# A change to a kernel

A Trainium2 kernel in raw Bass. Each change is traced through the code before it is run; then its result is given, and at the end why.

## The inputs

The reference program's inputs, by name, type and shape:

~~~text
x: float32 [2048, 128]
adj: int32 [2048, 2048]
L0_gnn_W_heads: float32 [8, 128, 128]
L0_gnn_a1: float32 [8, 128]
L0_gnn_a2: float32 [8, 128]
L0_gnn_W_out: float32 [1024, 128]
L0_gnn_b_out: float32 [128]
L1_gnn_W: float32 [128, 128]
L1_gnn_r: float32 [256, 1]
L2_gnn_W: float32 [128, 128]
L2_gnn_a: float32 [256, 1]
L3_gnn_W: float32 [128, 128]
L3_gnn_a: float32 [256, 1]
~~~

## The kernel

This version passes the check below. Parts that the changes do not touch are left out, as marked.

~~~python
import concourse.bass as bass
from concourse import mybir
from contextlib import ExitStack
def gat_stack(nc, x, adj_t, w0, w0_t, a0, w_out, b_out, w1_t, w1, r1, w2, w2_t, av2, w3, w3_t, av3, out):
    fp32, bf16, i32 = mybir.dt.float32, mybir.dt.bfloat16, mybir.dt.int32
    ALU, ACT, AX = mybir.AluOpType, mybir.ActivationFunctionType, mybir.AxisListType
    N, D = x.shape
    H = w0.shape[0]
    P = 128
    NT = N // P
    CH = N // 2
    NK = CH // P
    VW = D + 1
    RING = 8
    PER_BANK = 512 // VW
    NB = -(-NK // PER_BANK)
    STAGE = 5
    OUT_AT, DEN_AT = 10, 7
    Q = 32
# ... lines 20 to 27 stand in the diff
    ctx = ExitStack()
    with ctx:
        def sb(name, shape, dt=fp32):
            return ctx.enter_context(nc.sbuf_tensor(name, shape, dt))
        def sem(name):
            return ctx.enter_context(nc.semaphore(name))
        adjT = sb("adjT", [P, NT, N], bf16)
        stage = sb("stage", [P, STAGE, CH], i32)
        probs = sb("probs", [P, RING, CH])
        rho = sb("rho", [P, N])
        rho_rows = sb("rho_rows", [H, N])
        V = sb("V", [P, NT, VW])
        X = sb("X", [P, NT, D])
        hT = sb("hT", [P, N])
        rows = sb("rows", [P, 2, NK, D])
        xn = sb("xn", [P, NK, D])
        fill = sb("fill", [P, NK, D])
# ... lines 45 to 50 stand in the diff
        a0_sb = sb("a0_sb", [P, H, 2])
        aL_sb = sb("aL_sb", [P, 3, 2])
        wa0 = sb("wa0", [P, 2, H])
# ... lines 54 to 58 left out
        ident = sb("ident", [P, P])
        stats = sb("stats", [P, NT, 6])
        mv = sb("mv", [P, NT, 2])
        nwt = sb("nwt", [P, 4, NT])
        seed = sb("seed", [P, NT], i32)
        hsum = sb("hsum", [P, 4])
        hmean = sb("hmean", [P, 2])
        cmax = sb("cmax", [P, H])
        s2_col = sb("s2_col", [P, NT])
        c_row = sb("c_row", [H, 1])
        c_rep = sb("c_rep", [P, H])
        d_all = sb("d_all", [P, H, NT])
        t_all = sb("t_all", [P, H, NT])
        v_all = sb("v_all", [P, H, NT])
        t_now = sb("t_now", [P, NT])
        v_now = sb("v_now", [P, NT])
        den = sb("den", [P, 4, NK])
        empty = sb("empty", [P, 2, NK])
        rho_dram = nc.dram_tensor("rho_dram", (H, N), fp32, kind="Internal").ap()
        acc = ctx.enter_context(nc.psum_tensor("acc", [P, 2, NB, 512], fp32))
# ... lines 79 to 94 stand in the diff
        wa_ready = sem("wa_ready")
        dve_step = sem("dve_step")
# ... lines 97 to 99 left out
        rstd_ready = sem("rstd_ready")
        norm_dve = sem("norm_dve")
        norm_act = sem("norm_act")
        hT_psum = sem("hT_psum")
        hT_ready = sem("hT_ready")
        s2_psum = sem("s2_psum")
        cmax_ready = sem("cmax_ready")
        cmaxT_psum = sem("cmaxT_psum")
        c_row_ready = sem("c_row_ready")
        c_psum = sem("c_psum")
        d_ready = sem("d_ready")
        tv_ready = sem("tv_ready")
        s1_psum = sem("s1_psum")
        r_ready = sem("r_ready")
        rho_ready = sem("rho_ready")
# ... lines 115 to 120 left out
        wh_psum = sem("wh_psum")
        wh_copied = sem("wh_copied")
        s1_copied = sem("s1_copied")
        v_ready = sem("v_ready")
        probs_ready = sem("probs_ready")
# ... lines 126 to 128 left out
        rows_ready = sem("rows_ready")
# ... lines 130 to 137 left out
        block = ctx.enter_context(nc.Block())
        x_v = x.rearrange("(t p) d -> p t d", p=P)
# ... lines 140 to 152 stand in the diff
                c, j = n // NT, n % NT
                if n >= STAGE:
                    sp.wait_ge(adj_ready, n - STAGE + 1)
                sp.dma_start(stage[:, n % STAGE, :], adj_t[j * P:(j + 1) * P, c * CH:(c + 1) * CH]).then_inc(adj_in[n % STAGE], 16)
            sp.wait_ge(x_written, 10)
            sp.dma_start(out_v[:, 0:NK, :], X[:, 0:NK, :]).then_inc(out_done, 16)
            sp.wait_ge(x_written, 12)
            sp.dma_start(out_v[:, NK:NT, :], X[:, NK:NT, :]).then_inc(out_done, 16)
            sp.wait_ge(out_done, 32)
        @block.gpsimd
        def _(pool):
            nc.gpsimd.memset(ident[:, :], 0.0).then_inc(ident_zero, 1)
# ... lines 165 to 170 stand in the diff
                pool.dma_start(WLt[:, l, :], w).then_inc(w_in, 16)
            for l, a in enumerate((r1, av2, av3)):
                pool.dma_start(aL_sb[:, l, :], a).then_inc(w_in, 16)
            pool.dma_start(bias_rep[:, :], b_out.rearrange("(o d) -> o d", o=1).to_broadcast([P, D])).then_inc(w_in, 16)
            pool.dma_start(Wout[:, :, :], w_out.rearrange("(h d) o -> d h o", h=H)).then_inc(w_in, 16)
            def load_rho(h, c):
                pool.dma_start(rho[:, c * CH:(c + 1) * CH],
                               rho_dram[bass.ds(h, 1), c * CH:(c + 1) * CH].to_broadcast([P, CH])).then_inc(rho_in[c], 16)
            for i, c in enumerate((1, 0)):
                pool.wait_ge(rho_ready, 2 * i + 4)
                pool.dma_start(rho_dram[:, c * CH:(c + 1) * CH], rho_rows[:, c * CH:(c + 1) * CH]).then_inc(rho_stored, 16)
# ... lines 182 to 184 left out
            with pool.Fori(0, H - 1) as h:
                for c in range(2):
                    pool.wait_ge(probs_ready, h * (2 * NT) + (c + 1) * NT)
                    load_rho(h + 1, c)
        @block.tensor
# ... lines 190 to 219 stand in the diff
                    last = nc.tensor.matmul(group(c, k), hT[:, at:at + P], w, start=True, stop=True)
                last.then_inc(s2_psum, 1)
            def s1(k, wa_s1, bank):
                nc.tensor.matmul(bank[0:wa_s1.shape[1], :], wa_s1, hT[:, k * 512:(k + 1) * 512],
                                 start=True, stop=True).then_inc(s1_psum, 1)
            def project(q, g, w, before=None):
                if g >= 2:
                    pe.wait_ge(v_ready, q * 4 + g - 1)
                elif before is not None:
                    pe.wait_ge(x_added, before + g)
                for k in range(4):
                    j = 4 * g + k
# ... lines 232 to 244 stand in the diff
                s1(0, wa_s1, side[:, 0, :])
                s1(1, wa_s1, side[:, 1, :])
            def keep_warm(count, where):
                for k in range(count):
                    nc.tensor.matmul(where, ident[:, :], ident[:, :], start=True, stop=True)
            def late_scores(n, wa_s1, w):
# ... lines 251 to 255 left out
                s1(3, wa_s1, side[:, 1, :])
            def rest_of_wh(q, w):
# ... lines 258 to 263 stand in the diff
                    last = nc.tensor.matmul(side[:, k, 0:cols], hmean[:, 1:2].to_broadcast([P, P]),
                                            w[:, k * cols:(k + 1) * cols], start=True, stop=True)
                last.then_inc(meanw_psum, 1)
            def unit(u, c, q, asides=(), later=None):
                if later is not None:
                    pe.wait_ge(wh_copied, 2 * later)
# ... lines 270 to 279 stand in the diff
                    last.then_inc(summed, 1)
                    for at, work in asides:
                        if at == j:
                            work()
# ... lines 284 to 303 left out
            pe.wait_ge(ident_ready, 1)
# ... lines 305 to 311 stand in the diff
                pe.wait_ge(w_in, 11 * 16)
                pe.wait_ge(meanw_ready, 1)
                for l in range(3):
                    last = nc.tensor.matmul(side[:, 0, 2 * l:2 * l + 2], WLt[:, l, :], aL_sb[:, l, :], start=True, stop=True)
                last.then_inc(waL_psum, 1)
# ... lines 317 to 342 stand in the diff
                    (11, lambda: project(h + 1, 0, w, before=4 * h + 2)),
                    (12, lambda: project(h + 1, 1, w, before=4 * h + 2)),
# ... lines 345 to 348 left out
            wa1 = wa_now[:, 0:1].to_broadcast([P, P])
# ... lines 350 to 374 left out
        def _(act):
            def cast(n0, n1):
                for n in range(n0, n1):
                    c, j = n // NT, n % NT
# ... lines 379 to 406 stand in the diff
                v_out = v_all[:, :, :] if heads > 1 else v_now[:, :]
# ... lines 408 to 432 stand in the diff
                    m = min(PER_BANK, NK - b * PER_BANK)
                    last = nc.scalar.activation(V[:, c * NK + b * PER_BANK:c * NK + b * PER_BANK + m, :],
                                                acc[:, c, b, 0:m * VW].rearrange("p (k v) -> p k v", k=m), ACT.Copy)
                last.then_inc(wh_copied, 1)
            def copy_early(n):
                copy_wh(n, 0)
                for k in range(2):
                    act.wait_ge(s1_psum, n * 4 + k + 3)
                    nc.scalar.activation(rho[:, k * 512:(k + 1) * 512], side[:, k, :], ACT.Copy).then_inc(s1_copied, 1)
# ... lines 442 to 473 left out
            def copy_transposed(u):
                for b in range(2):
                    act.wait_ge(hpT_psum, b + 1)
                    nc.scalar.activation(hpT[:, 4 * b:4 * b + 4, :], side[:, b, :].rearrange("p (k i) -> p k i", k=4),
                                         ACT.Copy).then_inc(hpT_ready, 1)
            def finish(u, c):
                act.wait_ge(rden_ready, u + 1)
# ... lines 481 to 500 stand in the diff
            cast(24, 2 * NT)
            with act.Fori(0, H - 1) as h:
# ... lines 503 to 509 stand in the diff
            finish(2 * H - 2, 0)
# ... lines 511 to 515 left out
            def start_layer(n, tv):
                relu_transposed(n, 1)
                copy_wh(n, 1)
                factors(n, 1)
                rho_exp(n * 4 + 2, 0, 1)
                act.wait_ge(wh_copied, 2 * n)
# ... lines 522 to 534 stand in the diff
                nonlinear(2 * l + U2, ACT.Exp)
# ... lines 536 to 539 left out
        def _(dve):
            steps = [0]
            base = [0]
            def link(ins):
# ... lines 544 to 558 stand in the diff
                nc.vector.memset(nwt[:, 2, first:end], 0.0)
                for k in range(first, end):
                    last = nc.vector.bn_aggr(mv[:, k, :], stats[:, k, :])
                link(last)
                y, v, s, m = (nwt[:, i, first:end] for i in range(4))
                link(nc.vector.tensor_scalar(v, mv[:, first:end, 1], EPS, None, ALU.add))
                link(nc.vector.tensor_scalar(seed[:, first:end], v.bitcast(i32), -0.5, 1597463007.0, ALU.mult, ALU.add))
                g = seed[:, first:end].bitcast(fp32)
                for it in range(3):
                    link(nc.vector.scalar_tensor_tensor(s, g, -0.5, g, ALU.mult, ALU.mult))
                    link(nc.vector.tensor_tensor(s, s, v, ALU.mult))
# ... lines 570 to 623 stand in the diff
                    to = rho[:, k * 512:(k + 1) * 512]
# ... lines 625 to 628 left out
                    else:
# ... lines 630 to 641 stand in the diff
                        if at == j:
                            work()
            def denominators(u, c, guard=True, store=False):
                dve.wait_ge(summed, (u + 1) * NT)
# ... lines 646 to 652 left out
            def divide(u, c, f):
                for k in range(NK):
                    if f is not None:
                        if k % 4 == 0:
                            dve.wait_ge(fill_ready, 2 * f + k // 4 + 1)
                        ins = nc.vector.scalar_tensor_tensor(rows[:, 0, k, :], group(c, k)[:, 0:D], den[:, 3, k:k + 1],
# ... lines 659 to 673 left out
            def add_projection(u, c):
                for b in range(2):
                    dve.wait_ge(proj_psum, 2 * u + b + 1)
                    at = X[:, c * NK + 4 * b:c * NK + 4 * b + 4, :]
# ... lines 678 to 683 left out
            def add_elu(u, c):
                at = [X[:, c * NK + 4 * b:c * NK + 4 * b + 4, :] for b in range(2)]
                for b in range(2):
                    dve.wait_ge(rows_ready, 2 * u + b + 2)
                    last = nc.vector.scalar_tensor_tensor(at[b], rows[:, 0, 4 * b:4 * b + 4, :], 0.0, at[b], ALU.max, ALU.add)
                link(last)
                for b in range(2):
                    dve.wait_ge(act_ready, 2 * u + b + 1)
                    nc.vector.scalar_tensor_tensor(at[b], rows[:, 1, 4 * b:4 * b + 4, :], 1.0, at[b],
                                                   ALU.min, ALU.add).then_inc(x_written, 1)
            def add_gelu(u, c):
                for b in range(2):
# ... lines 696 to 708 stand in the diff
                        dve.wait_ge(rho_in[1], (h + 1) * 16)
                    elif j == 0 and not isinstance(h, int):
                        dve.wait_ge(rho_in[0], h * 16)
                    if blocks:
                        dve.wait_ge(adj_ready, c * NT + j + 1)
                return before
            def add_bias():
                dve.wait_ge(w_in, 11 * 16)
                link(nc.vector.memset(waL[:, 3, :], 0.0))
# ... lines 718 to 724 stand in the diff
                base[0] = h * PER + outside
                unit(2 * h + 1, 1, rho_and_adj(h, 1, True), head0_asides(2 * h, 0))
                dve.wait_ge(probs_ready, (2 * h + 2) * NT)
# ... lines 728 to 733 left out
            dve.wait_ge(waL_ready, 1)
# ... lines 735 to 749 stand in the diff
            def next_attention_vectors(n, l):
                dve.wait_ge(s1_psum, n * 4 + 6)
                nc.vector.tensor_copy(wa_now[:, :], waL[:, bass.ds(l, 1), :].rearrange("p a s -> p (a s)")
                                      if not isinstance(l, int) else waL[:, l, :]).then_inc(wa_ready, 1)
# ... lines 754 to 760 stand in the diff
            PER = PER_LATE
            outside, steps[0] = steps[0], 0
# ... lines 763 to 772 stand in the diff
                                  (9, lambda: link(nc.vector.tensor_scalar(X[:, :, :], X[:, :, :], 1.0, None, ALU.subtract)))))
                dve.wait_ge(rho_ready, 4 * l + 14)
# ... lines 775 to 781 stand in the diff
                assert steps[0] == PER, steps[0]
# ... lines 783 to 808 left out
~~~

## The check

Each version is built for the chip and then run in the instruction-level simulator with its race detector on. The run must end, and the outputs must be finite and agree with the reference within bounds. A version can fail by a data race, a semaphore race, a deadlock, NaN or inf, wrong values, a read of memory that it has not written, or a refusal by the build. The simulator fills memory that was never written with NaN and refuses most reads of bytes that still belong to an earlier tile.

## Change 1, to the kernel above

~~~diff
--- before.py
+++ after.py
@@ -20,8 +20,9 @@
     PER_LATE = 36
     WARM = 20
     WARM_FIRST = 28
-    WARM_START = (20, 4)
-    FIRST_SPLIT = (5, 6)
+    WARM_START = (20, 2)
+    LOG_EXP = "natural_log_exp_and_others"
+    MW = D + H
     WARM_SHORT = 4
     ALPHA, EPS = 0.2, 1e-5
     U1, U2 = 2 * H, 2 * H + 2
@@ -45,6 +46,9 @@
         hpT = sb("hpT", [P, NK, P])
         W0 = sb("W0", [P, H, D])
         Wout = sb("Wout", [P, H, D])
+        W0s = sb("W0s", [P, MW])
+        s2_all = sb("s2_all", [P, NT, H])
+        eps_col = sb("eps_col", [P, 1])
         WL = sb("WL", [P, 3, VW])
         W0t = sb("W0t", [P, H, D])
         WLt = sb("WLt", [P, 3, D])
@@ -79,16 +83,31 @@
         side = ctx.enter_context(nc.psum_tensor("side", [P, 2, 512], fp32))
         score_bank = acc[:, 0, 2, :]
         CT, CC, CW = 260, 390, 480
+        FT, FC = 140, 270
         idle = score_bank[:, CT:CT + P]
-        idle_first = acc[:, 1, 2, 0:P]
-        s1_banks = [acc[:, 1, 0, :], acc[:, 1, 1, :]]
-        first_banks = [side[:, 0, :], side[:, 1, :], acc[:, 0, 0, :], acc[:, 0, 1, :]]
+        first_scores = acc[:, 1, 2, :]
+        idle_first = first_scores[:, 300:300 + P]
+        first_banks = [side[:, 0, :], side[:, 1, :], acc[:, 1, 0, :], acc[:, 1, 1, :]]
         first_xn = [xn, rows[:, 0, :, :]]
         x_in = [sem(f"x_in{c}") for c in range(2)]
         w0_in = sem("w0_in")
         w0t_in = sem("w0t_in")
         w_in = sem("w_in")
         adj_in = [sem(f"adj_in{s}") for s in range(STAGE)]
+        eps_ready = sem("eps_ready")
+        var_ready = sem("var_ready")
+        log_ready = sem("log_ready")
+        root_ready = sem("root_ready")
+        w0s_in = sem("w0s_in")
+        first_norm_dve = sem("first_norm_dve")
+        first_norm_act = sem("first_norm_act")
+        first_hT_dve = sem("first_hT_dve")
+        first_hT_act = sem("first_hT_act")
+        first_hT_psum = sem("first_hT_psum")
+        first_wh = sem("first_wh")
+        first_v = sem("first_v")
+        first_half = sem("first_half")
+        first_copied = sem("first_copied")
         ident_zero = sem("ident_zero")
         ident_ready = sem("ident_ready")
         adj_ready = sem("adj_ready")
@@ -140,13 +159,15 @@
         out_v = out.rearrange("(t p) d -> p t d", p=P)
         def group(c, k):
             return acc[:, c, k // PER_BANK, (k % PER_BANK) * VW:(k % PER_BANK) * VW + VW]
-        def first_norm(n):
-            return isinstance(n, int) and n == 0
+        def first_group(t):
+            b, g = t // PER_BANK, t % PER_BANK
+            return acc[:, b // NB, b % NB, g * MW:(g + 1) * MW]
         @block.sync
         def _(sp):
             for c in range(2):
                 sp.dma_start(X[:, c * NK:(c + 1) * NK, :], x_v[:, c * NK:(c + 1) * NK, :]).then_inc(x_in[c], 16)
             sp.dma_start(a0_sb[:, :, :], a0).then_inc(w0t_in, 16)
+            sp.dma_start(W0s[:, 0:D], w0[0, :, :]).then_inc(w0s_in, 16)
             sp.dma_start(W0t[:, :, :], w0_t.rearrange("h d f -> d h f")).then_inc(w0t_in, 16)
             sp.dma_start(W0[:, :, :], w0.rearrange("h f d -> f h d")).then_inc(w0_in, 16)
             for n in range(2 * NT):
@@ -165,6 +186,8 @@
             pool.wait_ge(ident_zero, 1)
             nc.gpsimd.affine_select(out=ident[:, :], in_=ident[:, :], compare_op=ALU.not_equal, fill=1.0,
                                     base=0, pattern=[[-1, P]], channel_multiplier=1).then_inc(ident_ready, 1)
+            nc.gpsimd.memset(eps_col[:, :], EPS).then_inc(eps_ready, 1)
+            pool.wait_ge(x_in[1], 16)
             for l, w in enumerate((w1_t, w2, w3)):
                 pool.dma_start(WL[:, l, 0:D], w).then_inc(w_in, 16)
             for l, w in enumerate((w1, w2_t, w3_t)):
@@ -190,30 +213,32 @@
         def _(pe):
             def transpose_normed(n, c):
                 for r in range(2 * c, 2 * c + 2):
-                    pe.wait_ge(norm_act if r % 2 else norm_dve, 2 * n + c + 1)
+                    pe.wait_ge(norm_act if r % 2 else norm_dve, 2 * (n - 1) + c + 1)
                     for k in range(4):
                         last = nc.tensor.transpose(side[:, r % 2, k * P:(k + 1) * P],
                                                    xn[:, (r % 2) * 4 + k, :], ident[:, :])
                     last.then_inc(hT_psum, 1)
                 if c == 1:
                     keep_warm(WARM_SHORT, idle)
-                pe.wait_ge(hT_ready, n * 4 + 2 * c + 2)
+                pe.wait_ge(hT_ready, (n - 1) * 4 + 2 * c + 2)
                 if c == 0:
                     pe.wait_ge(wa_ready, n + 1)
-            def transpose_first(c):
-                for r in range(2 * c, 2 * c + 2):
-                    pe.wait_ge(norm_dve, c + 1)
-                    if r % 2:
-                        pe.wait_ge(norm_act, c + 1)
-                    for k in range(4):
-                        last = nc.tensor.transpose(first_banks[r][:, k * P:(k + 1) * P],
-                                                   first_xn[c][:, (r % 2) * 4 + k, :], ident[:, :])
-                    last.then_inc(hT_psum, 1)
-            def s2_of_heads(c):
-                for j in range(c * NK, (c + 1) * NK):
-                    last = nc.tensor.matmul(score_bank[:, j * H:(j + 1) * H], hT[:, j * P:(j + 1) * P],
-                                            wa0[:, 1, :], start=True, stop=True)
-                last.then_inc(s2_psum, 1)
+            def transpose_first(r):
+                pe.wait_ge(first_norm_dve, r + 1)
+                pe.wait_ge(first_norm_act, r + 1)
+                for k in range(4):
+                    last = nc.tensor.transpose(first_banks[r][:, k * P:(k + 1) * P],
+                                               first_xn[r // 2][:, (r % 2) * 4 + k, :], ident[:, :])
+                last.then_inc(first_hT_psum, 1)
+            def first_wh_and_s2():
+                pe.wait_ge(wa_ready, 1)
+                pe.wait_ge(w0s_in, 16)
+                for t in range(NT):
+                    if t % 4 == 0:
+                        pe.wait_ge(first_hT_act if t % 8 else first_hT_dve, t // 8 + 1)
+                    last = nc.tensor.matmul(first_group(t), hT[:, t * P:(t + 1) * P], W0s[:, :], start=True, stop=True)
+                    if t % PER_BANK == PER_BANK - 1 or t == NT - 1:
+                        last.then_inc(first_wh, 1)
             def wh_and_s2(c, w):
                 for k in range(NK):
                     at = (c * NK + k) * P
@@ -232,13 +257,12 @@
                     last = nc.tensor.matmul(side[:, g % 2, k * D:(k + 1) * D], hT[:, j * P:(j + 1) * P], w,
                                             start=True, stop=True)
                 last.then_inc(wh_psum, 1)
-            def spread_max(n, heads, meanwhile=None):
+            def spread_max(n, heads):
+                bank, ct, cc = (first_scores, FT, FC) if heads > 1 else (score_bank, CT, CC)
                 pe.wait_ge(cmax_ready, n + 1)
-                nc.tensor.transpose(score_bank[0:heads, CT:CT + P], cmax[:, 0:heads], ident[:, :]).then_inc(cmaxT_psum, 1)
-                if meanwhile is not None:
-                    meanwhile()
+                nc.tensor.transpose(bank[0:heads, ct:ct + P], cmax[:, 0:heads], ident[:, :]).then_inc(cmaxT_psum, 1)
                 pe.wait_ge(c_row_ready, n + 1)
-                nc.tensor.matmul(score_bank[:, CC:CC + heads], c_row[0:heads, 0:1].to_broadcast([heads, P]),
+                nc.tensor.matmul(bank[:, cc:cc + heads], c_row[0:heads, 0:1].to_broadcast([heads, P]),
                                  ident[0:heads, 0:heads], start=True, stop=True).then_inc(c_psum, 1)
             def early_scores(n, wa_s1, w):
                 wh_and_s2(0, w)
@@ -258,6 +282,8 @@
                 return ((1, lambda: project(q, 2, w)), (3, lambda: project(q, 3, w)))
             def mean_rows(m, w, heads, sem_free, value):
                 pe.wait_ge(hmean_ready, m)
+                if heads > 1:
+                    pe.wait_ge(w0_in, 16)
                 pe.wait_ge(sem_free, value)
                 cols = min(512, heads * D)
                 for k in range(heads * D // cols):
@@ -270,10 +296,17 @@
                 for j in range(NT):
                     if j == 0 and not (isinstance(u, int) and u == 0):
                         pe.wait_ge(rows_ready, 2 * u - 1)
-                    if c == 0 and j % 4 == 0:
+                    first = j == 0 and isinstance(u, int) and u == 0
+                    if first:
+                        pe.wait_ge(first_v, 1)
+                        pe.wait_ge(first_half, 1)
+                    elif c == 0 and (j % 4 == 0 or isinstance(u, int) and u == 0 and j == 1):
                         pe.wait_ge(v_ready, q * 4 + j // 4 + 1)
-                    pe.wait_ge(probs_ready, u * NT + j + 1)
+                    if not first:
+                        pe.wait_ge(probs_ready, u * NT + j + 1)
                     for k in range(NK):
+                        if first and k == NK // 2:
+                            pe.wait_ge(probs_ready, 1)
                         last = nc.tensor.matmul(group(c, k), probs[:, j % RING, k * P:(k + 1) * P], V[:, j, :],
                                                 start=(j == 0 and k % PER_BANK == 0), stop=(j == NT - 1),
                                                 skip_group_check=True)
@@ -305,7 +338,7 @@
             keep_warm(WARM_START[0], idle_first)
             pe.wait_ge(w0t_in, 32)
             for h in range(H):
-                last = nc.tensor.matmul(score_bank[:, CW + 2 * h:CW + 2 * h + 2], W0t[:, h, :], a0_sb[:, h, :],
+                last = nc.tensor.matmul(first_scores[:, CW + 2 * h:CW + 2 * h + 2], W0t[:, h, :], a0_sb[:, h, :],
                                         start=True, stop=True)
             last.then_inc(wa_psum, 1)
             def later_vectors():
@@ -317,26 +350,20 @@
             keep_warm(WARM_START[1], idle_first)
             wa1 = wa0[:, 0, :]
             wa_head = wa0[:, 0, 0:1].to_broadcast([P, P])
-            for c in range(2):
-                transpose_first(c)
-            pe.wait_ge(wa_ready, 1)
-            for c in range(2):
-                pe.wait_ge(hT_ready, 2 * c + 2)
-                s2_of_heads(c)
-            spread_max(0, H, lambda: s1(0, wa_head, s1_banks[0]))
-            s1(1, wa_head, s1_banks[1])
-            pe.wait_ge(w0_in, 16)
-            project(0, 0, W0[:, 0, :])
-            project(0, 1, W0[:, 0, :])
+            for r in range(4):
+                transpose_first(r)
+            first_wh_and_s2()
+            s1(0, wa_head, side[:, 0, :])
+            spread_max(0, H)
+            s1(1, wa_head, side[:, 1, :])
             def rows_of_heads(c):
                 pe.wait_ge(r_ready, 4 - 2 * c)
                 for k in range(2):
-                    s1(2 * c + k, wa1, s1_banks[k])
-            unit(0, 0, 0, ((0, lambda: rows_of_heads(1)), (4, lambda: rows_of_heads(0))) + rest_of_wh(0, W0[:, 0, :]) + (
-                (7, lambda: mean_rows(1, W0[:, :, :].rearrange("p h d -> p (h d)"), H, v_ready, 4)),
-                (13, later_vectors)))
+                    s1(2 * c + k, wa1, side[:, k, :])
+            unit(0, 0, 0, ((1, lambda: rows_of_heads(1)), (5, lambda: rows_of_heads(0)),
+                           (9, lambda: mean_rows(1, W0[:, :, :].rearrange("p h d -> p (h d)"), H, r_ready, 6)),
+                           (14, later_vectors)))
             pe.wait_ge(waL_ready, 1)
-            pe.wait_ge(r_ready, 6)
             with pe.Fori(0, H - 1) as h:
                 w = head_of(W0, h + 1)
                 unit(2 * h + 1, 1, h, aside(2 * h, h, head_of(Wout, h)) + (
@@ -379,28 +406,47 @@
                     act.wait_ge(adj_in[n % STAGE], 16 * (n // STAGE + 1))
                     nc.scalar.activation(adjT[:, j, c * CH:(c + 1) * CH], stage[:, n % STAGE, :], ACT.Sign).then_inc(adj_ready, 1)
             def relu_transposed(n, c):
-                act.wait_ge(rstd_ready, n + 1 if first_norm(n) else 2 * n + c)
+                act.wait_ge(rstd_ready, 2 * n + c)
                 for k in range(4, NK):
                     at = c * NK + k
                     last = nc.scalar.activation(xn[:, k, :], X[:, at, :], ACT.Identity, bias=nwt[:, 3, at:at + 1],
                                                 scale=nwt[:, 0, at:at + 1])
                 last.then_inc(norm_act, 1)
                 for r in range(2 * c, 2 * c + 2):
-                    act.wait_ge(hT_psum, n * 4 + r + 1)
+                    act.wait_ge(hT_psum, (n - 1) * 4 + r + 1)
                     nc.scalar.activation(hT[:, r * 512:(r + 1) * 512], side[:, r % 2, :], ACT.Relu,
                                          accum_out=hsum[:, r:r + 1]).then_inc(hT_ready, 1)
-            def first_relu_transposed():
+            def first_inverse_root():
+                act.wait_ge(eps_ready, 1)
+                act.wait_ge(var_ready, 1)
+                nc.scalar.activation(nwt[:, 2, :], mv[:, :, 1], ACT.Ln, bias=eps_col[:, 0:1]).then_inc(log_ready, 1)
+                act.wait_ge(log_ready, 1)
+                nc.scalar.activation(nwt[:, 0, :], nwt[:, 2, :], ACT.Exp, scale=-0.5).then_inc(root_ready, 1)
+            def first_transposed():
                 act.wait_ge(rstd_ready, 1)
-                for c in range(2):
-                    for k in range(FIRST_SPLIT[c], NK):
-                        at = c * NK + k
-                        last = nc.scalar.activation(first_xn[c][:, k, :], X[:, at, :], ACT.Identity, bias=nwt[:, 3, at:at + 1],
-                                                    scale=nwt[:, 0, at:at + 1])
-                    last.then_inc(norm_act, 1)
                 for r in range(4):
-                    act.wait_ge(hT_psum, r + 1)
+                    for k in range(2, 4):
+                        at = 4 * r + k
+                        last = nc.scalar.activation(first_xn[r // 2][:, at % NK, :], X[:, at, :], ACT.Identity,
+                                                    bias=nwt[:, 3, at:at + 1], scale=nwt[:, 0, at:at + 1])
+                    last.then_inc(first_norm_act, 1)
+                for r in (1, 3):
+                    act.wait_ge(first_hT_psum, r + 1)
                     nc.scalar.activation(hT[:, r * 512:(r + 1) * 512], first_banks[r], ACT.Relu,
-                                         accum_out=hsum[:, r:r + 1]).then_inc(hT_ready, 1)
+                                         accum_out=hsum[:, r:r + 1]).then_inc(first_hT_act, 1)
+            def first_copy_wh(b):
+                act.wait_ge(first_wh, b + 1)
+                ins = nc.scalar.activation(V[:, PER_BANK * b:PER_BANK * (b + 1), 0:D],
+                                           acc[:, 0, b, 0:PER_BANK * MW].rearrange("p (g m) -> p g m", m=MW)[:, :, 0:D], ACT.Copy)
+                ins.then_inc(first_copied, 1)
+            def first_scale_v(g):
+                for t in range(4 * g, 4 * g + 4):
+                    where = V[:, t, 0:D] if t < NK + 1 else first_group(t)[:, 0:D]
+                    last = nc.scalar.activation(V[:, t, 0:D], where, ACT.Copy, scale=v_all[:, 0, t:t + 1])
+                    if t == 0:
+                        last.then_inc(first_v, 1)
+                        rho_exp(0, 0, 1, (1,))
+                last.then_inc(v_ready, 1)
             def factors(n, heads):
                 act.wait_ge(d_ready, n + 1)
                 t_out = t_all[:, :, :] if heads > 1 else t_now[:, :]
@@ -408,25 +454,23 @@
                 d_in = d_all[:, :, :] if heads > 1 else d_all[:, 0, :]
                 nc.scalar.activation(t_out, d_in, ACT.Exp, scale=1 - ALPHA).then_inc(tv_ready, 1)
                 nc.scalar.activation(v_out, d_in, ACT.Exp, scale=ALPHA).then_inc(tv_ready, 1)
-            def rho_exp(count, c, heads):
+            def rho_exp(count, c, heads, which=(0, 1)):
                 r_buf = rho_rows if heads > 1 else rho
-                for k in range(2 * c, 2 * c + 2):
+                for k in (2 * c + i for i in which):
                     act.wait_ge(r_ready, count + k % 2 + 1)
                     nc.scalar.activation(r_buf[:, k * 512:(k + 1) * 512], r_buf[:, k * 512:(k + 1) * 512], ACT.Exp,
                                          scale=-(1 - ALPHA)).then_inc(rho_ready, 1)
-            def scale_v(q, between=None):
+            def scale_v(q):
                 for g in range(4):
-                    act.wait_ge(wh_psum, q * 4 + g + 1)
+                    act.wait_ge(wh_psum, (q - 1) * 4 + g + 1)
                     nc.scalar.activation(V[:, 4 * g:4 * g + 4, D], v_now[:, 4 * g:4 * g + 4], ACT.Copy)
                     for k in range(4):
                         last = nc.scalar.activation(V[:, 4 * g + k, 0:D], side[:, g % 2, k * D:(k + 1) * D], ACT.Copy,
                                                     scale=v_now[:, 4 * g + k:4 * g + k + 1])
                     last.then_inc(v_ready, 1)
-                    if between is not None:
-                        between(g)
             def copy_wh(n, c):
                 if c == 0:
-                    act.wait_ge(s2_psum, 2 * n + 1)
+                    act.wait_ge(s2_psum, 2 * n - 1)
                 else:
                     act.wait_ge(cmax_ready, n + 1)
                 for b in range(NB):
@@ -481,20 +525,37 @@
                 fill_rows(c)
                 nonlinear(u, ACT.Exp)
                 move_blocks(u)
+            nc.scalar.preload_act_table_set(LOG_EXP)
             act.wait_ge(wa_psum, 1)
-            nc.scalar.activation(wa0[:, :, :], score_bank[:, CW:CW + 2 * H].rearrange("p (h s) -> p s h", s=2),
-                                 ACT.Copy).then_inc(wa_ready, 1)
-            first_relu_transposed()
-            cast(0, 4)
+            wa_scores = first_scores[:, CW:CW + 2 * H].rearrange("p (h s) -> p s h", s=2)
+            nc.scalar.activation(W0s[:, D:MW], wa_scores[:, 1, :], ACT.Copy)
+            nc.scalar.activation(wa0[:, :, :], wa_scores, ACT.Copy).then_inc(wa_ready, 1)
+            first_inverse_root()
+            first_transposed()
+            for b in range(NB):
+                cast(b, b + 1)
+                first_copy_wh(b)
+            cast(3, 4)
             factors(0, H)
-            rho_exp(0, 0, 1)
+            rho_exp(0, 0, 1, (0,))
             act.wait_ge(tv_ready, 2)
-            nc.scalar.activation(v_now[:, :], v_all[:, 0, :], ACT.Copy).then_inc(tv_ready, 1)
-            act.wait_ge(tv_ready, 3)
-            scale_v(0, lambda g: (cast(4 + 3 * g, 7 + 3 * g), g == 1 and rho_exp(2, 1, H), g == 2 and rho_exp(4, 0, H)))
+            nc.scalar.activation(V[:, :, D], v_all[:, 0, :], ACT.Copy)
+            act.wait_ge(first_copied, NB)
+            first_scale_v(0)
+            cast(4, 6)
+            first_scale_v(1)
+            cast(6, 9)
+            first_scale_v(2)
+            cast(9, 12)
+            first_scale_v(3)
+            cast(12, 15)
+            rho_exp(2, 1, H)
+            cast(15, 20)
+            rho_exp(4, 0, H)
+            cast(20, 23)
             copy_mean(1, H)
             take_mean(mean_w[:, 0:D], 1)
-            cast(16, 24)
+            cast(23, 24)
             act.wait_ge(waL_psum, 1)
             nc.scalar.activation(WL[:, 0:3, D], side[:, 0, 1:6:2], ACT.Copy)
             nc.scalar.activation(waL[:, 0:3, :], side[:, 0, 0:6].rearrange("p (l s) -> p l s", l=3), ACT.Copy).then_inc(waL_ready, 1)
@@ -503,7 +564,7 @@
                 finish(2 * h, 0)
                 nc.scalar.activation(v_now[:, :], v_all[:, bass.ds(h + 1, 1), :].rearrange("p a t -> p (a t)"),
                                      ACT.Copy).then_inc(tv_ready, 1)
-                act.wait_ge(tv_ready, h + 4)
+                act.wait_ge(tv_ready, h + 3)
                 scale_v(h + 1)
                 finish(2 * h + 1, 1)
                 take_mean(mean_w[:, bass.ds((h + 1) * D, D)], h + 2)
@@ -522,13 +583,13 @@
                 act.wait_ge(tv_ready, tv)
                 scale_v_later(n, range(4))
                 rho_exp(n * 4 + 4, 1, 1)
-            start_layer(1, H + 4)
+            start_layer(1, H + 3)
             nonlinear(U1, ACT.Gelu)
             relu_transposed(2, 0)
             nonlinear(U1 + 1, ACT.Gelu)
             with act.Fori(0, 2) as l:
                 copy_early(l + 2)
-                start_layer(l + 2, 2 * l + (H + 6))
+                start_layer(l + 2, 2 * l + (H + 5))
                 copy_mean(l + 2, 1)
                 take_mean(mean_w[:, 0:D], l + (H + 1))
                 fill_rows(0)
@@ -544,15 +605,56 @@
                 steps[0] += 1
                 ins.then_inc(dve_step, 1)
                 dve.wait_ge(dve_step, base[0] + steps[0])
-            def norm(n, halves, last_added=None):
-                first, end = halves[0] * NK, (halves[-1] + 1) * NK
+            def first_norm():
+                for c in range(2):
+                    dve.wait_ge(x_in[c], 16)
+                    for k in range(c * NK, (c + 1) * NK):
+                        last = nc.vector.bn_stats(stats[:, k, :], X[:, k, :])
+                    link(last)
+                    nc.vector.memset(nwt[:, 1, c * NK:(c + 1) * NK], 0.0)
+                    for k in range(c * NK, (c + 1) * NK):
+                        last = nc.vector.bn_aggr(mv[:, k, :], stats[:, k, :])
+                last.then_inc(var_ready, 1)
+                y, s, m = (nwt[:, i, :] for i in (0, 1, 3))
+                dve.wait_ge(root_ready, 1)
+                link(nc.vector.scalar_tensor_tensor(s, y, -0.5, y, ALU.mult, ALU.mult))
+                link(nc.vector.scalar_tensor_tensor(s, mv[:, :, 1], EPS, s, ALU.add, ALU.mult))
+                link(nc.vector.scalar_tensor_tensor(y, s, 1.5, y, ALU.add, ALU.mult))
+                nc.vector.scalar_tensor_tensor(m, mv[:, :, 0], -1.0, y, ALU.mult, ALU.mult).then_inc(rstd_ready, 1)
+                for r in range(4):
+                    for k in range(2):
+                        at = 4 * r + k
+                        ins = nc.vector.tensor_scalar(first_xn[r // 2][:, at % NK, :], X[:, at, :], mv[:, at, 0:1],
+                                                      nwt[:, 0, at:at + 1], ALU.subtract, ALU.mult)
+                    ins.then_inc(first_norm_dve, 1)
+                for r in (0, 2):
+                    dve.wait_ge(first_hT_psum, r + 1)
+                    nc.vector.tensor_scalar(hT[:, r * 512:(r + 1) * 512], first_banks[r], 0.0, None,
+                                            ALU.max).then_inc(first_hT_dve, 1)
+            def first_center():
+                dve.wait_ge(first_wh, NB)
+                s2 = [s2_all[:, 3 * PER_BANK * i:3 * PER_BANK * (i + 1), :] for i in range(2)]
+                nc.vector.tensor_copy(s2_all[:, 0:NB * PER_BANK, :].rearrange("p (b g) h -> p b g h", g=PER_BANK),
+                                      acc[:, 0, :, 0:PER_BANK * MW].rearrange("p b (g m) -> p b g m", m=MW)[:, :, :, D:MW])
+                dve.wait_ge(first_wh, 2 * NB)
+                nc.vector.tensor_copy(s2_all[:, NB * PER_BANK:NT - 1, :].rearrange("p (b g) h -> p b g h", g=PER_BANK),
+                                      acc[:, 1, 0:2, 0:PER_BANK * MW].rearrange("p b (g m) -> p b g m", m=MW)[:, :, :, D:MW])
+                link(nc.vector.tensor_copy(s2_all[:, NT - 1, :], first_scores[:, D:MW]))
+                s2 = s2_all[:, :, :].rearrange("p t h -> p h t")
+                nc.vector.tensor_reduce(cmax[:, :], s2, AX.X, ALU.max).then_inc(cmax_ready, 1)
+                dve.wait_ge(cmaxT_psum, 1)
+                nc.vector.tensor_reduce(c_row[:, :], first_scores[0:H, FT:FT + P], AX.X, ALU.max).then_inc(c_row_ready, 1)
+                dve.wait_ge(c_psum, 1)
+                link(nc.vector.tensor_copy(c_rep[:, :], first_scores[:, FC:FC + H]))
+                nc.vector.tensor_tensor(d_all[:, :, :], s2, c_rep[:, :].rearrange("p (h t) -> p h t", t=1)
+                                        .to_broadcast([P, H, NT]), ALU.subtract).then_inc(d_ready, 1)
+            def norm(n, c, last_added=None):
+                first, end = c * NK, (c + 1) * NK
                 for k in range(first, end):
-                    if first_norm(n) and k % NK == 0:
-                        dve.wait_ge(x_in[k // NK], 16)
-                    elif isinstance(n, int) and n == 1:
+                    if isinstance(n, int) and n == 1:
                         if k == first:
                             dve.wait_ge(dve_step, last_added)
-                    elif not first_norm(n) and k % 4 == 0:
+                    elif k % 4 == 0:
                         dve.wait_ge(x_written, (n - 2) * 4 + k // 4 + 1)
                     last = nc.vector.bn_stats(stats[:, k, :], X[:, k, :])
                 link(last)
@@ -570,54 +672,48 @@
                     link(nc.vector.scalar_tensor_tensor(y, s, 1.5, g, ALU.add, ALU.mult))
                     g = y
                 nc.vector.scalar_tensor_tensor(m, mv[:, first:end, 0], -1.0, y, ALU.mult, ALU.mult).then_inc(rstd_ready, 1)
-                for c in halves:
-                    if not first_norm(n):
-                        dve.wait_ge(hT_psum, n * 4 + 2 * c)
-                    for k in range(FIRST_SPLIT[c] if first_norm(n) else 4):
-                        at = c * NK + k
-                        ins = nc.vector.tensor_scalar((first_xn[c] if first_norm(n) else xn)[:, k, :], X[:, at, :], mv[:, at, 0:1], nwt[:, 0, at:at + 1],
-                                                      ALU.subtract, ALU.mult)
-                    ins.then_inc(norm_dve, 1)
+                dve.wait_ge(hT_psum, (n - 1) * 4 + 2 * c)
+                for k in range(4):
+                    at = c * NK + k
+                    ins = nc.vector.tensor_scalar(xn[:, k, :], X[:, at, :], mv[:, at, 0:1], nwt[:, 0, at:at + 1],
+                                                  ALU.subtract, ALU.mult)
+                ins.then_inc(norm_dve, 1)
             def last_columns(to, c):
                 full = NK // PER_BANK
                 nc.vector.tensor_copy(to[:, 0:full * PER_BANK].rearrange("p (b g) -> p b g", g=PER_BANK),
                                       acc[:, c, 0:full, D:D + PER_BANK * VW - D:VW])
                 link(nc.vector.tensor_copy(to[:, full * PER_BANK:NK],
                                            acc[:, c, full, D:D + (NK - full * PER_BANK - 1) * VW + 1:VW]))
-            def center(n, heads):
-                if heads == 1:
-                    dve.wait_ge(wh_copied, 2 * n - 1)
-                    nc.vector.tensor_copy(s2_col[:, 0:NK], V[:, 0:NK, D])
-                dve.wait_ge(s2_psum, 2 * n + 2)
-                if heads > 1:
-                    s2 = score_bank[:, 0:NT * heads].rearrange("p (t h) -> p h t", h=heads)
+            def center(n):
+                dve.wait_ge(wh_copied, 2 * n - 1)
+                nc.vector.tensor_copy(s2_col[:, 0:NK], V[:, 0:NK, D])
+                dve.wait_ge(s2_psum, 2 * n)
+                last_columns(s2_col[:, NK:NT], 1)
+                nc.vector.tensor_reduce(cmax[:, 0:1], s2_col[:, :], AX.X, ALU.max).then_inc(cmax_ready, 1)
+                dve.wait_ge(cmaxT_psum, n + 1)
+                nc.vector.tensor_reduce(c_row[0:1, :], score_bank[0:1, CT:CT + P], AX.X, ALU.max).then_inc(c_row_ready, 1)
+                dve.wait_ge(c_psum, n + 1)
+                link(nc.vector.tensor_copy(c_rep[:, 0:1], score_bank[:, CC:CC + 1]))
+                nc.vector.tensor_scalar(d_all[:, 0, :], s2_col[:, :], c_rep[:, 0:1], None, ALU.subtract).then_inc(d_ready, 1)
+            def mean(n, m):
+                if isinstance(n, int):
+                    dve.wait_ge(first_hT_act, 2)
+                    dve.wait_ge(first_hT_dve, 2)
+                    link(nc.vector.tensor_reduce(hsum[:, 0:4:2], hT[:, :].rearrange("p (r i) -> p r i", r=4)[:, 0:4:2, :],
+                                                 AX.X, ALU.add))
                 else:
-                    last_columns(s2_col[:, NK:NT], 1)
-                    s2 = s2_col[:, :]
-                nc.vector.tensor_reduce(cmax[:, 0:heads], s2, AX.X, ALU.max).then_inc(cmax_ready, 1)
-                dve.wait_ge(cmaxT_psum, n + 1)
-                nc.vector.tensor_reduce(c_row[0:heads, :], score_bank[0:heads, CT:CT + P], AX.X, ALU.max).then_inc(c_row_ready, 1)
-                dve.wait_ge(c_psum, n + 1)
-                link(nc.vector.tensor_copy(c_rep[:, 0:heads], score_bank[:, CC:CC + heads]))
-                if heads > 1:
-                    last = nc.vector.tensor_tensor(d_all[:, :, :], s2, c_rep[:, 0:heads].rearrange("p (h t) -> p h t", t=1)
-                                                   .to_broadcast([P, heads, NT]), ALU.subtract)
-                else:
-                    last = nc.vector.tensor_scalar(d_all[:, 0, :], s2, c_rep[:, 0:1], None, ALU.subtract)
-                last.then_inc(d_ready, 1)
-            def mean(n, m):
-                dve.wait_ge(hT_ready, n * 4 + 4)
+                    dve.wait_ge(hT_ready, n * 4)
                 link(nc.vector.tensor_reduce(hmean[:, 0:1], hsum[:, :], AX.X, ALU.add))
                 nc.vector.tensor_scalar(hmean[:, 1:2], hmean[:, 0:1], 1.0 / N, None, ALU.mult).then_inc(hmean_ready, 1)
             def r_rows_of_heads(c):
                 for k in range(2):
                     dve.wait_ge(s1_psum, 5 - 2 * c + k)
-                    nc.vector.tensor_scalar(rho_rows[:, (2 * c + k) * 512:(2 * c + k + 1) * 512], s1_banks[k][0:H, :],
+                    nc.vector.tensor_scalar(rho_rows[:, (2 * c + k) * 512:(2 * c + k + 1) * 512], side[0:H, k, :],
                                             c_row[:, 0:1], 0.0, ALU.add, ALU.max).then_inc(r_ready, 1)
             def r_of_first_head():
                 for k in range(2):
                     dve.wait_ge(s1_psum, k + 1)
-                    nc.vector.tensor_scalar(rho[:, k * 512:(k + 1) * 512], s1_banks[k], c_rep[:, 0:1], 0.0,
+                    nc.vector.tensor_scalar(rho[:, k * 512:(k + 1) * 512], side[:, k, :], c_rep[:, 0:1], 0.0,
                                             ALU.add, ALU.max).then_inc(r_ready, 1)
             def r_rows(n, c, heads):
                 for k in range(2 * c, 2 * c + 2):
@@ -630,12 +726,20 @@
                         dve.wait_ge(s1_psum, n * 4 + k + 3)
                         s1_rows = side[:, k % 2, :]
                     nc.vector.tensor_scalar(to, s1_rows, c_s[0:m, 0:1], 0.0, ALU.add, ALU.max).then_inc(r_ready, 1)
-            def unit(u, c, before=None, asides=()):
+            def unit(u, c, before=None, asides=(), t_now=t_now):
                 for j in range(NT):
                     if before is not None:
                         before(j)
                     if not (isinstance(u, int) and u * NT + j < RING):
                         dve.wait_ge(summed, u * NT + j - RING + 1)
+                    if j == 0 and isinstance(u, int) and u == 0:
+                        dve.wait_ge(rho_ready, 1)
+                        nc.vector.scalar_tensor_tensor(probs[:, 0, 0:512], rho[:, 0:512], t_now[:, 0:1], adjT[:, 0, 0:512],
+                                                       ALU.max, ALU.mult).then_inc(first_half, 1)
+                        dve.wait_ge(rho_ready, 2)
+                        nc.vector.scalar_tensor_tensor(probs[:, 0, 512:CH], rho[:, 512:CH], t_now[:, 0:1], adjT[:, 0, 512:CH],
+                                                       ALU.max, ALU.mult).then_inc(probs_ready, 1)
+                        continue
                     nc.vector.scalar_tensor_tensor(probs[:, j % RING, :], rho[:, c * CH:(c + 1) * CH], t_now[:, j:j + 1],
                                                    adjT[:, j, c * CH:(c + 1) * CH], ALU.max, ALU.mult).then_inc(probs_ready, 1)
                     for at, work in asides:
@@ -696,13 +800,13 @@
                     at = X[:, c * NK + 4 * b:c * NK + 4 * b + 4, :]
                     dve.wait_ge(act_ready, 2 * u + b + 1)
                     nc.vector.tensor_tensor(at, at, rows[:, 1, 4 * b:4 * b + 4, :], ALU.add).then_inc(x_written, 1)
-            norm(0, (0, 1))
-            center(0, H)
+            first_norm()
+            first_center()
             r_of_first_head()
             dve.wait_ge(tv_ready, 1)
-            nc.vector.tensor_copy(t_now[:, :], t_all[:, 0, :]).then_inc(rows_ready, 1)
-            dve.wait_ge(rows_ready, 1)
-            dve.wait_ge(rho_ready, 2)
+            def first_t():
+                nc.vector.tensor_copy(t_now[:, :], t_all[:, 0, :]).then_inc(rows_ready, 1)
+                dve.wait_ge(rows_ready, 1)
             def rho_and_adj(h, c, blocks):
                 def before(j):
                     if j == 0 and c == 1:
@@ -718,7 +822,8 @@
                 nc.vector.tensor_tensor(X[:, :, :], X[:, :, :], bias_rep[:, :].rearrange("p (a d) -> p a d", a=1)
                                         .to_broadcast([P, NT, D]), ALU.add).then_inc(x_added, 1)
                 dve.wait_ge(x_added, 1)
-            unit(0, 0, rho_and_adj(0, 0, True), ((3, lambda: r_rows_of_heads(1)), (4, lambda: mean(0, 1)), (6, lambda: r_rows_of_heads(0)), (8, add_bias)))
+            unit(0, 0, rho_and_adj(0, 0, True), ((5, lambda: r_rows_of_heads(1)), (6, lambda: mean(0, 1)), (9, lambda: r_rows_of_heads(0)), (12, add_bias),
+                                                   (15, first_t)), t_all[:, 0, :])
             PER = 1 + 2 * 4
             outside, steps[0] = steps[0], 0
             with dve.Fori(0, H - 1) as h:
@@ -735,15 +840,15 @@
             nc.vector.tensor_copy(wa_now[:, :], waL[:, 0, :]).then_inc(wa_ready, 1)
             dve.wait_ge(x_added, 4 * H - 1)
             last_link = base[0] + steps[0]
-            norm(1, (0,), last_link)
+            norm(1, 0, last_link)
             for _, work in head0_asides(2 * H - 1, 1, store=False):
                 work()
             dve.wait_ge(x_added, 4 * H + 1)
             last_link = base[0] + steps[0]
-            norm(1, (1,), last_link)
-            center(1, 1)
+            norm(1, 1, last_link)
+            center(1)
             r_rows(1, 0, 1)
-            dve.wait_ge(tv_ready, H + 3)
+            dve.wait_ge(tv_ready, H + 2)
             dve.wait_ge(rho_ready, 8)
             unit(U1, 0, None, ((5, lambda: r_rows(1, 1, 1)),))
             dve.wait_ge(rho_ready, 10)
@@ -754,7 +859,7 @@
             unit(U1 + 1, 1, None, ((DEN_AT, lambda: denominators(U1, 0, False)),
                                    (DEN_AT + 1, lambda: divide(U1, 0, None)),
                                    (DEN_AT + 4, lambda: add_gelu(U1, 0)),
-                                   (15, lambda: (next_attention_vectors(1, 1), norm(2, (0,))))))
+                                   (15, lambda: (next_attention_vectors(1, 1), norm(2, 0)))))
             denominators(U1 + 1, 1, False)
             divide(U1 + 1, 1, None)
             add_gelu(U1 + 1, 1)
@@ -763,10 +868,10 @@
             with dve.Fori(0, 2) as l:
                 base[0] = l * PER + outside
                 n, u, f = l + 2, 2 * l + U2, 2 * l + 2 * H
-                norm(n, (1,))
-                center(n, 1)
+                norm(n, 1)
+                center(n)
                 r_rows(n, 0, 1)
-                dve.wait_ge(tv_ready, 2 * l + (H + 5))
+                dve.wait_ge(tv_ready, 2 * l + (H + 4))
                 dve.wait_ge(rho_ready, 4 * l + 12)
                 unit(u, 0, None, ((2, lambda: mean(n, n)),
                                   (5, lambda: r_rows(n, 1, 1)),
@@ -775,7 +880,7 @@
                 unit(u + 1, 1, None, ((DEN_AT, lambda: denominators(u, 0)),
                                       (DEN_AT + 2, lambda: divide(u, 0, f)),
                                       (DEN_AT + 4, lambda: add_elu(u, 0)),
-                                      (15, lambda: (next_attention_vectors(n, l + 2), norm(n + 1, (0,))))))
+                                      (15, lambda: (next_attention_vectors(n, l + 2), norm(n + 1, 0)))))
                 denominators(u + 1, 1)
                 divide(u + 1, 1, f + 1)
                 add_elu(u + 1, 1)
~~~

### Trace

1. Hunks in order.
 - Constants: `WARM_START` becomes (20, 2), `FIRST_SPLIT` goes, and `LOG_EXP` and `MW = D + H` arrive.
 - SBUF: `W0s`, `s2_all`, `eps_col`.
 - PSUM names: `first_scores = acc[:, 1, 2, :]`, `idle_first` at columns 300:428 of it, `FT`/`FC` at 140/270, and `first_banks` on side 0, side 1, acc[1,0], acc[1,1].
 - Semaphores: a separate `first_*` family, plus `eps_ready`, `var_ready`, `log_ready`, `root_ready`, `w0s_in`.
 - Sync and pool: `W0s` load, `eps_col` memset, a wait on `x_in[1]`.
 - PE: first layer by quarters, `first_wh_and_s2`, `spread_max` on `first_scores`, split first matmul of unit 0, wa scores moved into `first_scores`, new asides.
 - ACT: log/exp root, first copies and scaling, new cast order, renumbered waits.
 - DVE: `first_norm`, `first_center`, `mean`, halved first probs, renumbered counts, `first_t` at 15.

2. Shapes. `cast(24, 2 * NT)` and the layout fit NT=16, NK=8. `score_bank` uses bank index 2, and CT=260 follows two groups of 129, so D=128, VW=129, PER_BANK=3, NB=3. With a head count up to 8, MW is at most 136 and three groups take 408 columns of 512. Tile 15 gives b=5, so it sits in acc[1,2] columns 0:MW, below FT=140. The transpose at 140:268, the spread at 270, idle at 300:428 and wa at 480 do not overlap by address.

3. Does first Wh overwrite a transpose still being read? r=2 lives in acc[1,0] and tile 9 writes there. Tile 8 waits `first_hT_dve` for 8//8+1=2, which is r=2 read. r=3 lives in acc[1,1], and tile 12 first waits `first_hT_act` for 2. Tile 0 waits dve 1 and tile 4 waits act 1. The hT quarters are therefore written before use, and the last bank, written by tile 15, holds no transpose.

4. wa scores. PE writes `first_scores[:, CW + 2 * h:CW + 2 * h + 2]` and increments `wa_psum`. It then runs `keep_warm(WARM_START[1], idle_first)`, two matmuls into `first_scores[:, 300:428]`. ACT waits `wa_psum` 1 and reads `wa_scores` twice, from the same acc[:,1,2]. Is anything between them? PE waits `wa_ready` 1 only in `first_wh_and_s2`, after both the warm matmuls and the transposes. So PE writes all four quadrants of this bank while ACT reads it. Before the change, wa sat in `score_bank` = acc[0,2] and idle in acc[1,2], two banks. The Trainium skill's PSUM page counts a TensorE write against a ScalarE read in one bank and quadrant as a collision, even at disjoint columns. The two matmuls are issued directly behind the increment, with only the `w_in` aside definition between, so overlap is possible on the normal schedule.

5. The copy of s2. ACT in `first_copy_wh(2)` waits `first_wh` 3 and reads acc[0,2]. DVE in `first_center` waits `first_wh` for NB=3 and reads `acc[:, 0, :, ...]`, banks 0 to 2. Does `first_copied` order them? DVE never waits on it; ACT waits on it alone. Both are released by the same third increment, and earlier copies can also be in flight. The PSUM page makes ScalarE read against VectorE read on one bank and quadrant a collision too. In the old code, `copy_wh(n, 1)` waits `cmax_ready`, which keeps ACT off acc[1] until DVE has read its s2 columns, and half 0 takes s2 from `V`. The new path has no such separation.

6. acc[1] reads. `first_scale_v` reads `first_group(t)` for t from 9 on. ACT passes `factors(0, H)`, which waits `d_ready`, and that comes after all DVE reads of acc[1]. This pair is ordered. Unit 1 on PE overwrites acc[1] only after unit 0 waited `v_ready` 4 at j=12.

7. Unit 0 start. PE waits `first_v` and `first_half`. `first_v` follows `act.wait_ge(first_copied, NB)` and `d_ready`, so no reader of acc[0] remains. V tiles 0..8 come from the nine copied groups, matching `t < NK + 1`. Column D is written earlier on the in-order ACT queue. For j=1, v_ready 1; j=4, 2; j=12, 4. Probs half one is incremented before k=0..3 is read, and k=4 waits `probs_ready` 1.

8. Deadlock trial. DVE j=0 needs rho_ready 2; ACT gives one before the scaling and one at t=0, needing only r_ready 2. DVE j=5 needs s1_psum 4, given after PE j=1. PE j=5 needs r_ready 4, given by DVE j=5. DVE j=9 needs s1_psum 6 and gives r_ready 6; PE j=9 then takes `mean_rows`. ACT has cast 15 tiles before waiting r_ready 4, so the ring advances. PE j=14 waits for ACT's mean copy, which needs no later DVE trip. No cycle appears.

9. Renumbering. `hT_psum` and `hT_ready` now start at layer 1: (n-1)*4+r+1 and (n-1)*4+2c+2. `mean` for n=2 waits hT_ready 8. s2_psum is 2n-1 then 2n. tv_ready is 2 after layer 0, H+1 after H-1 heads, and layer 1 makes it H+3; DVE waits H+2 for t. `scale_v` uses (q-1)*4. These agree.

10. Norm. ACT writes ln(var+eps) and exp(-0.5 ln), then DVE makes one Newton step: s=-0.5y², times (var+eps), plus 1.5, times y. `eps_ready` and `var_ready` are waited. `W0s` has its D columns under `w0s_in` and its H columns before `wa_ready`. `first_xn` tiles split 2/2 per quarter under both norm semaphores.

11. Dead line: `s2 = [s2_all[:, 3 * PER_BANK * i:3 * PER_BANK * (i + 1), :] ...]` asks for 9:18 of 16 at i=1. It is overwritten before any access. Whether the slice clamps or is refused is not shown, and the same holds for `preload_act_table_set`; neither can carry the verdict.

12. Weighing. The arithmetic, counts and waits hold. Two unordered pairs share a PSUM bank: the warm matmuls against ACT's wa read, met first, and DVE's s2 copy against ACT's Wh copy, met almost surely together. The forecast is a data race by PSUM bank conflict, with doubt left over whether the detector judges by bank or only by address.

Verdict before the run: it fails with a data race (chance of passing: 36 in 100).

### Result

The version was refused by the build.

~~~text
IndexError: slice (Some(9), Some(18), None) for dimension 1 is out of range [0, 16] for [128, 16, 8]
  line 911, in kernel: gat_stack(nc, *args, out)
  line 600, in gat_stack: @block.vector
  line 804, in _: first_center()
  line 636, in first_center: s2 = [s2_all[:, 3 * PER_BANK * i:3 * PER_BANK * (i + 1), :] for i in range(2)]
~~~

## Trying a fix

Step 11 found the line but wrongly let it off: the kernel's line 636 builds an unused list whose second entry, at i=1, slices 9 to 18 in a dimension of 16. Slices here do not clamp, so a repair must delete the list; no instruction uses it.

~~~diff
--- before.py
+++ after.py
@@ -634,5 +634,4 @@
             def first_center():
                 dve.wait_ge(first_wh, NB)
-                s2 = [s2_all[:, 3 * PER_BANK * i:3 * PER_BANK * (i + 1), :] for i in range(2)]
                 nc.vector.tensor_copy(s2_all[:, 0:NB * PER_BANK, :].rearrange("p (b g) h -> p b g h", g=PER_BANK),
                                       acc[:, 0, :, 0:PER_BANK * MW].rearrange("p b (g m) -> p b g m", m=MW)[:, :, :, D:MW])
~~~

The two live copies take 0:9 and 9:15 of `s2_all`, and the last takes 15, all inside 16; `first_wh` reaches 3 and 6 as they wait. The deletion changes no instruction or count. The refusal may have hidden a later fault: `preload_act_table_set` was never reached, and the shared PSUM banks of steps 4 and 5 remain if the detector judges by bank. Waits and renumbered counts otherwise agree, so a pass is more likely. Chance of passing: 72 in 100.

The patched version failed with a data race.

~~~text
PsumBankConflict: PSUM bank conflict (core 0): Activation READ(acc) and the earlier PE WRITE(acc) both use PSUM bank 5, partitions 0-31, and nothing orders them: the earlier instruction is PE instruction #30 and engine Activation is only synchronized with PE instructions through #28. Two engines may not access one 2048-byte PSUM bank within the same 32-partition quadrant at the same time, reads included and whether or not their bytes overlap (here partitions 0-127 on PE and 0-127 on Activation): the bank is one single-ported RAM per partition and the hardware does not arbitrate. On trn2 the NEFF runs to completion and NRT reports TRAINIUM_NC_ERROR_TYPE_PSUM_COLLISION (NRT_EXEC_COMPLETED_WITH_ERR, code 1004), a colliding read can return corrupted data and a colliding Activation or DVE write is mostly dropped; measured for every pairing of a PE write, an Activation read or write and a DVE read or write in one block, clean across quadrants and across banks. Order the two with a semaphore wait, or put them on different banks. (neuron-cc's scheduler fences such pairs, in a pass concourse 
~~~

### A second try, on top of the first

The first try cured the refusal; a race that it hid, the first pair of step 4, now shows. PSUM bank 5 is acc[1,2], that is `first_scores`. ACT waits `wa_psum`, incremented by the last score matmul, PE #28; #30 is the second of the two `keep_warm` matmuls behind it, which write `idle_first` in that bank while ACT reads `wa_scores`. Moving the scores there set it off. The message is cut at its end. A repair needs another bank for those matmuls: `idle`, in acc[0,2], has no reader until `first_wh` is 3. The same slip is in step 5: that third increment frees both DVE's s2 copy and ACT's `first_copy_wh(2)` on acc[0,2]. DVE must also wait for `first_copied`, which ACT raises without needing `first_center`.

~~~diff
--- before.py
+++ after.py
@@ -348,5 +348,5 @@
                     last = nc.tensor.matmul(side[:, 0, 2 * l:2 * l + 2], WLt[:, l, :], aL_sb[:, l, :], start=True, stop=True)
                 last.then_inc(waL_psum, 1)
-            keep_warm(WARM_START[1], idle_first)
+            keep_warm(WARM_START[1], idle)
             wa1 = wa0[:, 0, :]
             wa_head = wa0[:, 0, 0:1].to_broadcast([P, P])
@@ -634,4 +634,5 @@
             def first_center():
                 dve.wait_ge(first_wh, NB)
+                dve.wait_ge(first_copied, NB)
                 nc.vector.tensor_copy(s2_all[:, 0:NB * PER_BANK, :].rearrange("p (b g) h -> p b g h", g=PER_BANK),
                                       acc[:, 0, :, 0:PER_BANK * MW].rearrange("p b (g m) -> p b g m", m=MW)[:, :, :, D:MW])
~~~

Bank 5 gets no PE write between the score matmuls and tile 15, which follows `wa_ready`. Tiles 6 to 8 overwrite `idle` in PE order. The new wait closes no cycle: ACT reaches `first_copied` 3 needing only adjacency loads and tiles 0 to 8, whose `first_hT_dve` counts DVE gives earlier. ACT's reads of acc[1] follow `d_ready`. A bank conflict or count touching left-out lines is the remaining risk, so a pass is likely. Chance of passing: 82 in 100.

The patched version passed the check.

The pass confirms both hunks together; the DVE wait was not tested alone, and nothing was run on a chip. The patch cures the faults, giving up overlap of DVE's s2 copy with ACT's Wh copies. Corrections: "must delete the list": bounds inside 16 would also get past that refusal. "`preload_act_table_set` was never reached": the traceback shows that `@block.vector` runs its body at once, and the ACT block stands before it, so the build had already accepted that call. "A repair needs another bank": the message also allows a semaphore wait between the two. "Tiles 6 to 8": only 7 and 8 overlap `idle`. "needing only": ACT also needs `var_ready` and `rstd_ready`, which DVE gives in `first_norm`, before the new wait. "ACT's reads of acc[1] follow `d_ready`": its `wa_scores` and `first_banks[3]` reads precede it.

## Why change 1 failed

The rule comes from the first message: a slice end beyond the dimension is refused when the slice is formed, used or not. The old kernel had no `s2_all` to slice.

The second rule comes from the second run: accesses by two engines to one PSUM bank and quadrant need an order between them, even at disjoint columns. Before the change, ACT's first Wh read was from `side` and DVE's s2 read from `score_bank`.

On a chip. The build refuses this version, so no program exists and nothing reaches a chip.

The trace in hindsight. Step 11 had the right numbers, then set the line aside as a "Dead line" whose outcome "is not shown". It treated lack of use as harmless, although the comprehension runs while the kernel is built, and a build refusal precedes any race. The printed shape and slice end deserved the verdict.

Step 12 ranked two PSUM pairs first, and its forecast of a data race was wrong for this version. With the line gone, the second run reported the pair of step 4, so that finding was right and the doubt whether the detector judges by bank is settled: it does. No run reported the pair of step 5; the code leaves it unordered, and the patched version orders it with the wait for `first_copied`.

To carry over. When a change adds or alters a slice, compare its bounds with the declared shape, for every index of a comprehension or loop, even if the result is never used, because the builder checks the slice when it is formed. Then look for the races that a build refusal hides.
